# A change to a kernel

A Trainium2 kernel in raw Bass. Each change is traced through the code before it is run; then its result is given, and at the end why.

## The inputs

The reference program's inputs, by name, type and shape:

~~~text
L0_attn_x: float32 [8, 512, 128]
L0_attn_W_in: float32 [128, 1056]
L0_attn_A_log: float32 [32]
L0_attn_dt_bias: float32 [32]
L0_attn_B_norm_bias: float32 [1, 64]
L0_attn_C_norm_bias: float32 [1, 64]
L0_attn_W_out: float32 [256, 128]
L0_ffn_W_r: float32 [128, 128]
L0_ffn_W_k: float32 [128, 128]
L0_ffn_W_v: float32 [128, 128]
L0_ffn_mu_r: float32 [128]
L0_ffn_mu_k: float32 [128]
~~~

## The kernel

This version passes the check below. Parts that the changes do not touch are left out, as marked.

~~~python
from contextlib import ExitStack
import numpy as np
import concourse.bass as bass
from concourse import mybir
F32 = mybir.dt.float32
F32R = mybir.dt.float32r
I32 = mybir.dt.int32
ALU = mybir.AluOpType
ACT = mybir.ActivationFunctionType
AX_X = mybir.AxisListType.X
B, T, D = 8, 512, 128
L = 64
NC_ = T // L
NQ = B // 2
NT = NC_ * NQ
H, P, R, N = 32, 8, 2, 64
DI = H * P
G3 = R + 1
O_BC, O_Z, O_X, O_S = 0, G3 * N, G3 * N + DI, G3 * N + DI + DI * R
NS = 3 * H
# ... lines 21 to 24 left out
SCALE2_INV = float(N * R)
# ... lines 26 to 38 left out
CONSTS = ["ident", "centring", "shift", "edge", "masks", "tri", "ones", "centre", "other", "late", "early", "hot"]
def constants():
    k, m = np.arange(128)[:, None], np.arange(128)[None, :]
    same, kl, ml = k // L == m // L, k % L, m % L
    mid = L // 2 - 1
    mats = {
# ... lines 45 to 52 left out
        "late": ~same & (kl > mid),
        "early": ~same & (kl <= mid),
        "hot": (kl == m) & (m < L),
# ... lines 56 to 59 left out
def build(nc, x, w_in, a_log, dt_bias, bc_bias, w_out, w_r, w_k, w_v, mu, consts, out, force_general=False):
    ctx = ExitStack()
    with ctx:
# ... lines 63 to 70 left out
        def wait_past(eng, semaphore, value):
            if not isinstance(value, int) or value > 0:
                eng.wait_ge(semaphore, value)
# ... lines 74 to 112 left out
        w_s = sb("w_s", 128, NS)
        rsn = sb("rsn", 128, 2)
        one = sb("one", 128, 1)
        def ps(n):
            return ctx.enter_context(nc.psum_tensor(f"bank{n}", [128, 512], F32))
        bank = [ps(n) for n in range(4)]
# ... lines 119 to 130 stand in the diff
        s_x = [sem(f"x_loaded{c}") for c in range(NC_)]
        s_w, s_wp = sem("w_scalars_loaded"), sem("w_in_loaded")
        s_w2 = sem("other_weights_loaded")
        s_a, s_dtb = sem("a_log_loaded"), sem("dt_bias_loaded")
        s_c, s_c2 = sem("identity_loaded"), sem("consts_loaded")
        s_ones = sem("fills_done")
# ... lines 137 to 144 left out
        TURN_BANKS, SCALAR_BANKS, W_BANKS = (0, 1, 4, 5), (2, 3, 7), (6, 0)
# ... lines 146 to 150 left out
        t_turn = [sem(f"table_turns{j}") for j in range(2)]
# ... lines 152 to 162 left out
        def within(n):
            return not isinstance(n, int) or 0 <= n < NT
# ... lines 165 to 170 left out
        def half(h):
            return slice(64 * h, 64 * h + 64)
        def carries(i):
            return not isinstance(i, int) or i < NT - NQ
# ... lines 175 to 184 left out
        zs = sb("zs", 128, NQ, DI)
        junk = sb("junk", 128, G3 * N)
        junk_y = sb("junk_y", 128, DI)
        junk_o = sb("junk_o", 128, D)
        msb = sb("msb", 128, 2, R)
        mse = sb("mse", 128, R)
        rb = sb("rb", 128, 2, R)
        wx = sb("wx", 128, 2, 2, H * R)
        x1 = sb("x1", 128, 2, DI * R)
        xg = sb("xg", 128, 2, DI * R)
        bt = sb("bt", 128, 2, 2, 128)
        sg = sb("sg", 128, 2, R, L)
        st = sb("st", 128, NQ, DI)
        sp = sb("sp", 128, DI)
        y = sb("y", 128, 2, DI)
        yt = sb("yt", 128, 2, 128)
        oh = sb("oh", 128, 128)
        xk = sb("xk", 128, DI * R)
        fk = sb("fk", 128, H)
        sk = sb("sk", 128, DI)
        yk = sb("yk", 128, DI)
        names = ("x_hi x_lo zbc_ps x_ps bc_ready rotated bc_turned rs_now x_silu z_silu sq_done mse_ready rb_ready w_ready "
                 "zec_ready x1_ready xg_ready t_ps t_sb sg_ps sg_ready p_ps p_added st_ready inter_ps y_ps y_ready ysq_done "
                 "yt_ps yt_sb o_ps o_sb st_zero weights").split()
        S = {n: sem(n) for n in names}
        G = {n: sem("g_" + n) for n in ("oh x1k fk_ps fk_sb s1 y_ps yk p_ps st zero own".split())}
# ... lines 211 to 225 left out
        cnames = ("x1 stats agg mom pow norm_bias normed tr_ps tr_sb carried shifted k_ps k_relu k_act r_ps th "
                  "v_ps f stats3 res outv").split()
        C = {n: sem("c_" + n) for n in cnames}
# ... lines 229 to 234 left out
        def tiles_in(c):
            return slice(c * NQ, c * NQ + NQ)
# ... lines 237 to 240 left out
        def tiles_in(u):
            return slice(lo(u), hi(u))
        def slot(i):
            return i // NQ % 2 * NQ + i % NQ
        def slots(u):
            return slice(slot(lo(u)), slot(hi(u) - 1) + 1)
        def columns(u):
            return slice(slots(u).start * 128, slots(u).stop * 128)
        def sequences(u):
            return slice(2 * slots(u).start, 2 * slots(u).stop)
# ... lines 251 to 260 left out
        rounds = []
        for c in range(2, NC_ + 1):
            rounds.append((column2(lo(c - 2)), column2(lo(c - 2)) + (2 * NQ if c >= 4 else NQ), c - 2, c - 4))
        for u2, u3 in ((7, -1), (8, -1), (-1, 5), (-1, 6), (-1, 7), (-1, 8)):
            first, n = (column2(lo(u2)), n_of(u2)) if u2 >= 0 else (column3(lo(u3)), n_of(u3))
            rounds.append((first, first + n, u2, u3))
        def round2(u):
            return [r[2] for r in rounds].index(u)
        def round3(u):
            return [r[3] for r in rounds].index(u)
        def last_use(k):
            for j in range(k - 1, -1, -1):
                if rounds[j][0] < rounds[k][1] and rounds[k][0] < rounds[j][1]:
                    return j + 1, hi(rounds[j][2]), hi(rounds[j][3])
            return 0, 0, 0
        def aggregated(k):
            return sum(r[1] - r[0] for r in rounds[:k + 1])
# ... lines 278 to 303 left out
        def _(pool):
# ... lines 305 to 310 left out
            nc.gpsimd.memset(st[:], 0.0).then_inc(S["st_zero"], 1)
# ... lines 312 to 326 left out
            late_t = slice(SPLIT_AT, NT)
# ... lines 328 to 339 left out
            def early(n, par):
# ... lines 341 to 343 left out
                nc.gpsimd.tensor_tensor(mse[:], msb[:, par], of_tile(eps_all, n).broadcast_to([128, R]), ALU.add)\
                    .then_inc(S["mse_ready"], 1)
                pool.wait_ge(S["mse_ready"], n + 1)
                nc.gpsimd.tensor_tensor(rb[:, par], mse[:], halfn[:, 0:R], ALU.pow).then_inc(S["rb_ready"], 1)
            def token_factors(n, par):
# ... lines 349 to 353 left out
                nc.gpsimd.tensor_tensor(wx[:, par].rearrange("p a (h r) -> p (a h) r", r=R),
                                        w2_of(n).unsqueeze(2).broadcast_to([128, 2 * H, R]),
                                        rb[:, par].unsqueeze(1).broadcast_to([128, 2 * H, R]),
                                        ALU.mult).then_inc(S["w_ready"], 1)
            def decayed_z(n, q):
                pool.wait_ge(S["z_silu"], n + 1)
                nc.gpsimd.tensor_tensor(zs[:, q].rearrange("p (h e) -> p h e", e=P),
                                        zs[:, q].rearrange("p (h e) -> p h e", e=P),
                                        at(ec_all, n).unsqueeze(2).broadcast_to([128, H, P]),
                                        ALU.mult).then_inc(S["zec_ready"], 1)
            def state(i, q):
                pool.wait_ge(S["p_added"], i + 1)
                pool.wait_ge(S["inter_ps"], i + 1)
                nc.gpsimd.tensor_tensor(st[:, q].rearrange("p (h e) -> p h e", e=P),
# ... lines 368 to 374 left out
            def rstd(k):
                used, n2, n3 = last_use(k)
                pool.wait_ge(C["mom"], k + 1)
                wait_past(pool, C["norm_bias"], used)
                wait_past(pool, C["normed"], n2)
                wait_past(pool, C["res"], n3)
                t = slice(rounds[k][0], rounds[k][1])
                nc.gpsimd.tensor_tensor(frs[:, t], fmo[:, t], halfn[:, 0:t.stop - t.start], ALU.pow).then_inc(C["pow"], 1)
# ... lines 383 to 390 left out
            def pool_outputs(u, part):
                pool.wait_ge(C["norm_bias"], round3(u) + 1)
                pool.wait_ge(C["outv"], lo(u) + part.start)
                for i in range(lo(u), hi(u))[part]:
                    pool.wait_ge(C["res"], i + 1)
                    nc.gpsimd.tensor_scalar(o_all[:, i], o_all[:, i], fnb[:, column3(i):column3(i) + 1], None,
                                            ALU.add).then_inc(C["outv"], 1)
            def ffn(n):
                c, q = divmod(n, NQ)
                if q == 0 and valid(c - 2):
                    rstd(c - 2)
                if q == 1 and valid(c - 2):
                    carry(c - 2)
                if q == 2 and valid(c - 1):
                    factors(c - 1)
            def last_ffn():
# ... lines 407 to 421 stand in the diff
                    lower_part(n + 3, (q + 3) % 2)
                ffn(n)
                if within(n + 2):
                    early(n + 2, q % 2)
                if within(n + 2):
                    token_factors(n + 2, q % 2)
                    decayed_z(n + 2, (q + 2) % NQ)
                if within(n) and not general and carries(n):
                    state(n, q)
# ... lines 431 to 444 left out
        def _(act):
# ... lines 446 to 455 left out
            def evacuate(n):
                act.wait_ge(a_tr, n + 1)
                nc.scalar.activation(xnT_all[:, 4 * n:4 * n + 4], bank[TURN_BANKS[n % 4]][:], ACT.Copy).then_inc(a_ev, 1)
            def tanh_lam(k):
                act.wait_ge(a_scaled, 2 * (k + 1))
                t = slice(k * AK, k * AK + AK)
# ... lines 462 to 467 left out
            nc.scalar.activation(w_s[:], bank[6][:, 0:NS], ACT.Copy).then_inc(s_ws, 1)
# ... lines 469 to 473 left out
            for j in range(2):
                act.wait_ge(s_wc, j + 1)
                nc.scalar.activation(w_hi[:, 480 * j:480 * j + 480], bank[W_BANKS[j]][:, 0:480], ACT.Copy).then_inc(s_whi, 1)
# ... lines 477 to 487 left out
            for j in range(2):
                act.wait_ge(p_cum, 1 + j)
                nc.scalar.activation(ec_all[:, 16 * j:16 * j + 16].rearrange("p t h -> p (t h)"), bank[CUM_BANKS[j]][:],
                                     ACT.Exp, scale=flag[:, 0:1]).then_inc(s2, 1)
                nc.scalar.activation(eg_all[:, 16 * j:16 * j + 16].rearrange("p t h -> p (t h)"), bank[CUM_BANKS[j]][:],
# ... lines 493 to 495 left out
            for j in range(2):
                act.wait_ge(p_decay, 1 + j)
                nc.scalar.activation(flat(f_all)[:, 512 * j:512 * j + 512], bank[DECAY_BANKS[j]][:], ACT.Exp).then_inc(s2, 1)
            act.wait_ge(s_warm, 1)
            nc.scalar.activation(halfpi[:, 1:2], halfpi[:, 0:1], ACT.Silu).then_inc(s2, 1)
            def cos_sin(j, t, slots=range(4)):
                act.wait_ge(t_turn[j], TURN_STEPS)
# ... lines 503 to 507 left out
            cos_sin(0, slice(0, NQ))
            def squares(n, par):
# ... lines 510 to 514 left out
                for r in range(R):
                    cols = slice(2 * r * N, (2 * r + 1) * N)
                    nc.scalar.activation(junk[:, cols], bank[0][:, cols], ACT.Square,
                                         scale=float(N) ** -0.5, accum_out=msb[:, par, r:r + 1])
                nc.scalar.activation(junk[:, N:2 * N], bank[0][:, N:2 * N], ACT.Square, scale=float(N) ** -0.5,
# ... lines 520 to 526 left out
            def z_gate(n, q):
                act.wait_ge(S["rs_now"], n + 1)
                if not isinstance(n, int) or n >= NQ:
                    act.wait_ge(S["y_ready"], n - NQ + 1)
                nc.scalar.activation(zs[:, q], bank[0][:, O_Z:O_Z + DI], ACT.Silu, scale=rsn[:, q % 2:q % 2 + 1])\
                    .then_inc(S["z_silu"], 1)
            def turned(n, par):
                act.wait_ge(S["t_ps"], n + 1)
                nc.scalar.activation(bt[:, par].rearrange("p g m -> p (g m)"), t_ps, ACT.Copy).then_inc(S["t_sb"], 1)
# ... lines 536 to 539 left out
            def late_ysq(i, par):
                act.wait_ge(S["ysq_done"], i)
                act.wait_ge(S["y_ready"], i + 1)
                nc.scalar.activation(junk_y[:], y[:, par], ACT.Square, scale=float(DI) ** -0.5,
# ... lines 544 to 550 left out
            def empty_ffn_bank(n):
                c, q = divmod(n, NQ)
                if q == 0 and valid(c - 3):
                    k_relu(c - 3)
# ... lines 555 to 558 left out
            def step(n, q):
                if within(n - 2):
                    late_o(n - 2)
                if within(n + 1):
                    x_gate(n + 1, (q + 1) % 2)
                    turned(n + 1, (q + 1) % 2)
                if within(n + 3) and not (isinstance(n, int) and n + 3 < 2):
                    copy_in(n + 3, (q + 3) % 2)
                empty_ffn_bank(n)
                if within(n - 1):
                    late_yt(n - 1)
                if within(n + 2):
# ... lines 571 to 573 left out
                if within(n - 1):
                    late_ysq(n - 1, (q + 1) % 2)
            def normed(u, part=slice(0, NQ)):
# ... lines 577 to 587 left out
            def turned_x(u):
# ... lines 589 to 594 left out
                nc.scalar.activation(prevT[:, b, 1:], x_t[:, :, 0:L - 1], ACT.Copy).then_inc(C["shifted"], 1)
            def k_relu(u):
                act.wait_ge(C["k_ps"], u + 1)
                wait_past(act, C["v_ps"], ahead(u) + 1)
                nc.scalar.activation(ka[:, columns(u)], ffn_bank("k", u)[:, 0:n_of(u) * 128], ACT.Relu)\
                    .then_inc(C["k_relu"], 1)
            def k_square(u):
                act.wait_ge(C["k_relu"], u + 1)
                nc.scalar.activation(ka[:, columns(u)], ka[:, columns(u)], ACT.Square).then_inc(C["k_act"], 1)
            def outputs(u):
                act.wait_ge(C["norm_bias"], round3(u) + 1)
                act.wait_ge(C["outv"], lo(u))
                for i in range(lo(u), hi(u)):
                    act.wait_ge(C["res"], i + 1)
                    nc.scalar.activation(o_all[:, i], o_all[:, i], ACT.Identity,
                                         bias=fnb[:, column3(i):column3(i) + 1]).then_inc(C["outv"], 1)
            def last_ffn():
                late_o(NT - 2)
                normed(6, slice(0, 2))
                late_yt(NT - 1)
                late_ysq(NT - 1, 1)
                normed(6, slice(2, 4))
                late_o(NT - 1)
                k_relu(5)
# ... lines 619 to 622 left out
                k_relu(6)
                k_square(6)
                turned_x(7)
                normed(8)
                gate_r(6)
                k_relu(7)
                k_square(7)
                turned_x(8)
                gate_r(7)
# ... lines 632 to 637 stand in the diff
            def ffn(n):
                c, q = divmod(n, NQ)
                if q == 0 and valid(c - 3):
                    k_square(c - 3)
                if q == 1 and valid(c - 2):
                    normed(c - 2)
                if q == 2 and valid(c - 4):
                    outputs(c - 4)
            act.wait_ge(S["st_zero"], 2)
            for n in range(-2, NT):
                step(n, n % NQ)
                ffn(n)
                if n < 0:
                    cos_sin(0, slice(NQ, NT // 2), range(2 * n + 4, 2 * n + 6))
                elif 0 < n < NQ:
                    cos_sin(1, slice(NT // 2, NT), ((0, 1), (2,), (3,))[n - 1])
            last_ffn()
        @block.tensor
        def _(pe):
            pe.wait_ge(s_c, 16)
            pe.wait_ge(s_w, 16)
            nc.tensor.matmul(bank[6][:, 0:NS], c_("centring"), w_sb[:, O_S:], start=True, stop=True).then_inc(s_ws, 1)
            def turn_x(n):
                pe.wait_ge(s_x[n], 32)
                wait_past(pe, a_ev, n - 3)
                for t in range(4 * n, 4 * n + 4):
                    mm = nc.tensor.transpose(bank[TURN_BANKS[n % 4]][:, (t % 4) * 128:(t % 4) * 128 + 128], x_all[:, t],
                                             c_("ident"))
                mm.then_inc(a_tr, 1)
            def project_scalars(n):
                pe.wait_ge(a_ev, n + 1)
                wait_past(pe, a_scaled, n - 2)
                for t in range(4 * n, 4 * n + 4):
                    mm = nc.tensor.matmul(bank[SCALAR_BANKS[n % 3]][:, (t % 4) * NS:(t % 4) * NS + NS], xnT_all[:, t], w_s[:],
                                          start=True, stop=True)
                mm.then_inc(a_mm, 1)
            def centre_w(j):
                pe.wait_ge(s_wp, 16)
                nc.tensor.matmul(bank[W_BANKS[j]][:, 0:480], c_("centring"), w_sb[:, 480 * j:480 * j + 480], start=True,
# ... lines 677 to 687 left out
            def project_bc(n, par):
# ... lines 689 to 691 left out
                for k, (a, b) in enumerate(parts):
                    mm = nc.tensor.matmul(zbc_ps[:, 0:O_X], a[:, par], b[:, 0:O_X], start=(k == 0), stop=(k == 2))
                mm.then_inc(S["zbc_ps"], 1)
            def project_x(n, par):
# ... lines 696 to 698 left out
                for k, (a, b) in enumerate(parts):
                    mm = nc.tensor.matmul(x_ps[:], a[:, par], b[:, O_X:O_S], start=(k == 0), stop=(k == 2))
                mm.then_inc(S["x_ps"], 1)
# ... lines 702 to 708 left out
            def decay_sums(j):
                pe.wait_ge(t_la, 1 + j)
                nc.tensor.matmul(bank[CUM_BANKS[j]][:], c_("centre"), lf[:, 512 * j:512 * j + 512], start=True,
# ... lines 712 to 714 left out
            def decay_to_next(j):
                w = 512 if j == 0 else 512 - E
                nc.tensor.matmul(bank[DECAY_BANKS[j]][:], c_("late"), lf[:, 512 * j:512 * j + 512], start=True, stop=False)
                nc.tensor.matmul(bank[DECAY_BANKS[j]][:, 0:w], c_("early"), lf[:, 512 * j + E:512 * j + E + w], start=False,
                                 stop=True).then_inc(p_decay, 1)
            def angle_sums(j):
                pe.wait_ge(t_th, 1 + j)
                nc.tensor.matmul(bank[ANGLE_BANKS[j]][:], c_("tri"), mt[:, 512 * j:512 * j + 512], start=True, stop=False)
                pe.wait_ge(t_pre, NC_ // 2 * (1 + j))
                nc.tensor.matmul(bank[ANGLE_BANKS[j]][:], c_("ones"), pre[:, 512 * j:512 * j + 512], start=False,
                                 stop=True).then_inc(p_ang, 1)
            bf, gf = flat(b_all), flat(g_all)
            def next_factors(j):
# ... lines 728 to 732 left out
                nc.tensor.matmul(bank[NEXT_BANKS[j]][:], c_("shift"), bf[:, 512 * j:512 * j + 512], start=True, stop=False)
                nc.tensor.matmul(bank[NEXT_BANKS[j]][:, 0:w], c_("edge"), bf[:, 512 * j + E:512 * j + E + w], start=False,
                                 stop=False)
                nc.tensor.matmul(bank[NEXT_BANKS[j]][:], c_("ident"), gf[:, 512 * j:512 * j + 512], start=False,
# ... lines 737 to 739 left out
            decay_sums(1)
            decay_to_next(0)
            decay_to_next(1)
            next_factors(0)
            angle_sums(1)
            next_factors(1)
# ... lines 746 to 751 stand in the diff
                mm.then_inc(S["t_ps"], 1)
            def score(n, par, general):
                pe.wait_ge(S["t_sb"], n + 1)
                pe.wait_ge(S["sg_ready"], n)
                if general:
# ... lines 757 to 764 stand in the diff
            def rx(buf, r):
                return buf.rearrange("p (h r e) -> p r h e", r=R, e=P)[:, r]
            def new_state(r, q, x):
                for h in range(2):
                    mm = nc.tensor.matmul(p_ps[half(1 - h)], turned_bc[half(h), q, 2 * r], rx(x, r)[half(h)],
                                          start=(r == 0), stop=(r == R - 1))
# ... lines 771 to 809 stand in the diff
                def token(t):
                    n = i * L + t
                    pe.wait_ge(G["oh"], n + 1)
                    wait_past(pe, G["fk_sb"], n)
                    wait_past(pe, G["st"], n)
                    nc.tensor.matmul(fk_ps, oh[:], s_all[:, i, 0:H], start=True, stop=True)\
                        .then_inc(G["fk_ps"], 1)
                    pe.wait_ge(G["s1"], n + 1)
                    wait_past(pe, G["yk"], n)
                    gate()
                    from_state(par, sk[:], True).then_inc(G["y_ps"], 1)
                    pe.wait_ge(G["x1k"], n + 1)
                    wait_past(pe, G["st"], n)
                    gate()
                    for r in range(R):
                        mm = new_state(r, q, xk[:])
                    mm.then_inc(G["p_ps"], 1)
                pe.wait_ge(S["sg_ready"], i + 1)
# ... lines 828 to 833 stand in the diff
                pe.wait_ge(S["yt_sb"], i)
# ... lines 835 to 841 stand in the diff
                pe.wait_ge(S["o_sb"], i)
                for k in range(2):
                    mm = nc.tensor.transpose(yt_ps[:, k * 128:k * 128 + 128], y[:, par, k * 128:k * 128 + 128],
                                             c_("ident"))
                mm.then_inc(S["yt_ps"], 1)
            def y_out(i):
# ... lines 848 to 850 left out
                for k in range(2):
                    mm = nc.tensor.matmul(o_ps, yt[:, k], wo_sb[:, k], start=(k == 0), stop=(k == 1))
                mm.then_inc(S["o_ps"], 1)
            cur = curT[:].rearrange("p b l -> p (b l)")
            prev = prevT[:].rearrange("p b l -> p (b l)")
            def turn_normed(u):
                pe.wait_ge(C["normed"], hi(u))
                if u == 0:
# ... lines 859 to 867 stand in the diff
                for k, i in enumerate(range(lo(u), hi(u))):
                    mm = nc.tensor.transpose(ffn_bank("t", u)[:, k * 128:k * 128 + 128], xn2[:, slot(i)], c_("ident"))
                mm.then_inc(C["tr_ps"], 1)
            def project_k(u, general, part=(0, 1)):
                pe.wait_ge(C["tr_sb"], u + 1)
                if u == 0:
# ... lines 874 to 881 stand in the diff
                if 0 in part:
                    pe.wait_ge(C["shifted"], u + 1)
                    nc.tensor.matmul(k_ps, w_cur[:, 0], cur[:, columns(u)], start=True, stop=False)
                if 1 in part:
                    pe.wait_ge(C["carried"], chunk_of(u) + 1)
                    nc.tensor.matmul(k_ps, w_prev[:, 0], prev[:, columns(u)], start=False, stop=True)\
                        .then_inc(C["k_ps"], 1)
            def project_r(u):
                pe.wait_ge(C["tr_sb"], u + 1)
                pe.wait_ge(C["shifted"], u + 1)
                pe.wait_ge(C["carried"], chunk_of(u) + 1)
                if u < 5:
                    pe.wait_ge(C["k_relu"], u + 1)
                elif u == 5:
                    pe.wait_ge(S["bc_ready"], NT)
                    pe.wait_ge(S["z_silu"], NT)
                elif u == 6:
                    pe.wait_ge(C["th"], 6)
                elif u == 7:
                    pe.wait_ge(S["y_ready"], NT)
                else:
                    pe.wait_ge(C["th"], 8)
                for k, i in enumerate(range(lo(u), hi(u))):
                    r_ps, at_i = ffn_bank("r", u)[:, k * D:k * D + D], slice(slot(i) * 128, slot(i) * 128 + 128)
                    nc.tensor.matmul(r_ps, cur[:, at_i], w_cur[:, 1], start=True, stop=False)
                    mm = nc.tensor.matmul(r_ps, prev[:, at_i], w_prev[:, 1], start=False, stop=True)
                mm.then_inc(C["r_ps"], 1)
            def project_v(u):
                pe.wait_ge(C["k_act"], u + 1)
                if u < 5:
                    pe.wait_ge(C["th"], u + 1)
# ... lines 913 to 919 stand in the diff
                    pe.wait_ge(C["k_relu"], 7)
                for k, i in enumerate(range(lo(u), hi(u))):
                    mm = nc.tensor.matmul(ffn_bank("v", u)[:, k * D:k * D + D], ka[:, slot(i) * 128:slot(i) * 128 + 128],
                                          wv_half[:], start=True, stop=True)
                mm.then_inc(C["v_ps"], 1)
            def last_ffn(general):
# ... lines 926 to 950 left out
                    turn_normed(c - 2)
                if q == 3 and valid(c - 2):
                    project_k(c - 2, general)
            def step(n, general):
                q, par, other = n % NQ, n % 2, (n + 1) % 2
                if 0 < n + 1 < NT:
# ... lines 957 to 970 stand in the diff
                    y_out(n - 1)
                if n < NT - 1:
                    ffn(n, general)
            def tiles(general):
                for n in range(-1, NT):
                    step(n, general)
# ... lines 977 to 987 left out
        def _(dve):
            vec = nc.vector
            def first_stats(k):
# ... lines 991 to 997 left out
                vec.tensor_tensor(mo[:, 1], st8[:, :, 2], st8[:, :, 5], ALU.add).then_inc(a_mo, 1)
# ... lines 999 to 1001 left out
                vec.scalar_tensor_tensor(out=mo[:, 3], in0=mo[:, 2], scalar=float(D // 4), in1=mo[:, 1], op0=ALU.mult,
                                         op1=ALU.add).then_inc(a_mo, 1)
                dve.wait_ge(a_mo, base + 4)
                vec.tensor_scalar(eps_all[:, k * AK:k * AK + AK], mo[:, 3], 1.0 / D, float(EPS_LN), ALU.mult, ALU.add)\
                    .then_inc(a_mo, 1)
            def scaled(k):
                dve.wait_ge(a_rs, k + 1)
                for n in (2 * k, 2 * k + 1):
                    t = slice(4 * n, 4 * n + 4)
                    dve.wait_ge(a_mm, n + 1)
                    vec.tensor_tensor(s_all[:, t], bank[SCALAR_BANKS[n % 3]][:, 0:4 * NS].rearrange("p (t s) -> p t s", t=4),
                                      rs_all[:, t].unsqueeze(2).broadcast_to([128, 4, NS]), ALU.mult).then_inc(a_scaled, 1)
                t = slice(k * AK, k * AK + AK)
                dve.wait_ge(a_scaled, 2 * k + 2)
                vec.tensor_tensor(dt_all[:, t], s_all[:, t, 0:H], dtb_sb[:].unsqueeze(1).broadcast_to([128, AK, H]),
                                  ALU.add).then_inc(a_dt, 1)
# ... lines 1018 to 1033 left out
            for j in range(2):
                dve.wait_ge(s_whi, j + 1)
                cols = slice(480 * j, 480 * j + 480)
                vec.tensor_tensor(w_lo[:, cols], bank[W_BANKS[j]][:, 0:480], w_hi[:, cols].bitcast(F32), ALU.subtract)\
                    .then_inc(s_split, 1)
            tiles_of = lambda j: slice(16 * j, 16 * j + 16)
            vec.memset(pre3[:, 0:NQ], 0.0).then_inc(t_pre, 1)
            for j in range(2):
                dve.wait_ge(a_exp, 2 * j + 2)
                dt = dt_all[:, tiles_of(j)]
                vec.tensor_scalar(dt, dt, 1e9, 1.0, ALU.min, ALU.add).then_inc(t_min, 1)
            dve.wait_ge(a_tanh, NT // AK)
            vec.tensor_scalar(b_all[:], b_all[:], 0.5, 0.5, ALU.mult, ALU.add).then_inc(t_sig, 1)
# ... lines 1047 to 1055 left out
            def thetas(j):
                t = tiles_of(j)
                vec.tensor_reduce(mdt[:, t], dt_all[:, t], AX_X, ALU.add).then_inc(t_mdt, 1)
# ... lines 1059 to 1063 left out
                for c in range(max(1, NC_ // 2 * j), NC_ // 2 * (1 + j)):
                    dve.wait_ge(t_pre, c)
                    vec.tensor_tensor(pre3[:, NQ * c:NQ * c + NQ], pre3[:, NQ * c - NQ:NQ * c],
                                      th_all[:, NQ * c - NQ:NQ * c], ALU.add).then_inc(t_pre, 1)
            def first_factors():
                t = slice(0, SPLIT_AT)
# ... lines 1070 to 1073 left out
            def whole_turns(j):
# ... lines 1075 to 1077 left out
                vec.tensor_scalar(tf, bank[ANGLE_BANKS[j]][:], float(1 / (2 * np.pi)), MAGIC, ALU.mult, ALU.add).then_inc(t_turn[j], 1)
                dve.wait_ge(t_turn[j], 1)
                vec.tensor_scalar(tf, tf, MAGIC, None, ALU.subtract).then_inc(t_turn[j], 1)
                dve.wait_ge(t_turn[j], 2)
                vec.scalar_tensor_tensor(out=af, in0=tf, scalar=-TWO_PI_HI, in1=bank[ANGLE_BANKS[j]][:], op0=ALU.mult,
                                         op1=ALU.add).then_inc(t_turn[j], 1)
            def sine_cosine_angles(j):
                tf, af = flat(turns)[:, cols_of(j)], flat(ang)[:, cols_of(j)]
                dve.wait_ge(t_turn[j], 3)
                vec.scalar_tensor_tensor(out=af, in0=tf, scalar=-TWO_PI_LO, in1=af, op0=ALU.mult, op1=ALU.add)\
                    .then_inc(t_turn[j], 1)
                dve.wait_ge(t_turn[j], 4)
                vec.tensor_scalar(flat(ang_in)[:, cols_of(j)], af, -PI_IN, PI_IN, ALU.max, ALU.min).then_inc(t_turn[j], 1)
                vec.scalar_tensor_tensor(out=tf, in0=af, scalar=-1.0, in1=af, op0=ALU.mult, op1=ALU.max)\
                    .then_inc(t_turn[j], 1)
            cols_of = lambda j: slice(512 * j, 512 * j + 512)
# ... lines 1094 to 1101 left out
            vec.tensor_reduce(wo_mean[:], wo_sb[:], AX_X, ALU.add).then_inc(s_wo, 1)
            def token_weights(j):
# ... lines 1104 to 1106 left out
                vec.tensor_tensor(w2_all[:, t, 0], bank[NEXT_BANKS[j]][:].rearrange("p (t h) -> p t h", h=H), eg_all[:, t],
# ... lines 1108 to 1111 left out
            def mixing_weights():
                dve.wait_ge(s_w2, 16 * 6)
                vec.tensor_scalar(one_less_mu[:], mu_sb[:], -1.0, 1.0, ALU.mult, ALU.add).then_inc(s_mix, 1)
# ... lines 1115 to 1123 left out
            def rotations(n, q):
# ... lines 1125 to 1130 left out
                vec.tensor_tensor(turned_bc[:, q].rearrange("p g (j n) -> p g j n", j=2), rot[:, :, 0], rot[:, :, 1],
                                  ALU.add).then_inc(S["bc_turned"], 1)
            def weighted_x(n, par, a):
# ... lines 1134 to 1136 left out
                vec.tensor_tensor((x1, xg)[a][:, par].rearrange("p (a e) -> p a e", e=P),
                                  x_ps[:].rearrange("p (a e) -> p a e", e=P),
                                  wx[:, par, a].unsqueeze(2).broadcast_to([128, H * R, P]),
                                  ALU.mult).then_inc(S[("x1_ready", "xg_ready")[a]], 1)
            def mask(n):
                dve.wait_ge(S["sg_ps"], n + 1)
                vec.tensor_tensor(sg[:], scores.unsqueeze(1).broadcast_to([128, 2, R, L]),
                                  c_("masks").rearrange("p (a m) -> p a m", a=2).unsqueeze(2)
                                  .broadcast_to([128, 2, R, L]), ALU.mult).then_inc(S["sg_ready"], 1)
            def state(i, q):
                dve.wait_ge(S["p_ps"], i + 1)
                dve.wait_ge(S["sg_ps"], i + 2)
                dve.wait_ge(S["st_ready"], i)
                vec.tensor_tensor(sp[:], p_ps, st[:, q], ALU.add).then_inc(S["p_added"], 1)
            def gated_y(n, q, par, general):
                dve.wait_ge(S["y_ps"], n + 1)
                dve.wait_ge(S["zec_ready"], n + 1)
                if not isinstance(n, int) or n >= 2:
# ... lines 1155 to 1163 stand in the diff
                vec.memset(yk[:], 0.0).then_inc(G["zero"], 1)
                def token(t):
                    n = i * L + t
                    hot = cm[:, CONSTS.index("hot"), bass.ds(t, 1) if not isinstance(t, int) else slice(t, t + 1)]
                    wait_past(dve, G["fk_ps"], n)
                    vec.tensor_scalar(oh[:], c_("other"), hot, None, ALU.mult).then_inc(G["oh"], 1)
                    wait_past(dve, G["p_ps"], n)
                    vec.tensor_scalar(xk[:], x1[:, par], hot, None, ALU.mult).then_inc(G["x1k"], 1)
                    dve.wait_ge(G["fk_ps"], n + 1)
                    vec.tensor_copy(fk[:], fk_ps).then_inc(G["fk_sb"], 1)
                    dve.wait_ge(G["fk_sb"], n + 1)
                    wait_past(dve, G["st"], n)
                    wait_past(dve, G["y_ps"], n)
                    vec.tensor_tensor(sk[:].rearrange("p (h e) -> p h e", e=P), st[:, q].rearrange("p (h e) -> p h e", e=P),
                                      fk[:].unsqueeze(2).broadcast_to([128, H, P]), ALU.mult).then_inc(G["s1"], 1)
# ... lines 1179 to 1185 stand in the diff
                    vec.tensor_tensor(st[:, q], p_ps, sk[:], ALU.add).then_inc(G["st"], 1)
                steps(dve, L, token, first=1 if isinstance(i, int) and i == 0 else 0)
                dve.wait_ge(G["yk"], (i + 1) * L)
            def factor_terms(u):
                t = tiles_in(u)
                dve.wait_ge(S["o_sb"], hi(u))
                dve.wait_ge(S["ysq_done"], hi(u))
                vec.scalar_tensor_tensor(out=tokc[:, 1, t], in0=ysq_all[:, t, 0], scalar=EPS_LN, in1=osq_all[:, t, 0],
                                         op0=ALU.mult, op1=ALU.add).then_inc(fac_v, 1)
                vec.tensor_tensor(tokc[:, 2, t], csq_all[:, t, 0], eps_all[:, t], ALU.add).then_inc(fac_v, 1)
                dve.wait_ge(fac_v, FAC_STEPS * u + 2)
                vec.scalar_tensor_tensor(out=tokc[:, 6, t], in0=tokc[:, 2, t], scalar=EPS_LN * EPS_RMS * SCALE2_INV,
                                         in1=tokc[:, 1, t], op0=ALU.mult, op1=ALU.add).then_inc(fac_v, 1)
            def residual(u):
                dve.wait_ge(fac_p, u + 1)
                for i in range(lo(u), hi(u)):
                    vec.scalar_tensor_tensor(out=x_all[:, i], in0=o_all[:, i], scalar=tokc[:, 7, i:i + 1],
                                             in1=x_all[:, i], op0=ALU.mult, op1=ALU.add).then_inc(C["x1"], 1)
            def stats2(u):
                for i in range(lo(u), hi(u)):
                    dve.wait_ge(C["x1"], i + 1)
                    vec.bn_stats(fst[:, column2(i)], x_all[:, i]).then_inc(C["stats"], 1)
            def moments(k):
                used, n2, n3 = last_use(k)
                wait_past(dve, C["norm_bias"], used)
                wait_past(dve, C["pow"], used)
                wait_past(dve, C["stats"], hi(rounds[k][2]))
                wait_past(dve, C["stats3"], hi(rounds[k][3]))
                t = slice(rounds[k][0], rounds[k][1])
                for j in range(t.start, t.stop):
                    vec.bn_aggr(fag[:, j], fst[:, j]).then_inc(C["agg"], 1)
                dve.wait_ge(C["agg"], aggregated(k))
                vec.tensor_scalar(fmo[:, t], fag[:, t, 1], EPS_LN, None, ALU.add).then_inc(C["mom"], 1)
            def norm_biases(k):
                used, n2, n3 = last_use(k)
                dve.wait_ge(C["pow"], k + 1)
                wait_past(dve, C["normed"], n2)
                wait_past(dve, C["outv"], n3)
                t = slice(rounds[k][0], rounds[k][1])
                vec.scalar_tensor_tensor(out=fnb[:, t], in0=fag[:, t, 0], scalar=-1.0, in1=frs[:, t], op0=ALU.mult,
                                         op1=ALU.mult).then_inc(C["norm_bias"], 1)
            def gated_v(u):
# ... lines 1228 to 1230 left out
                for k, i in enumerate(range(lo(u), hi(u))):
                    vec.scalar_tensor_tensor(out=ff[:, slot(i)], in0=th[:, slot(i)], scalar=1.0,
                                             in1=ffn_bank("v", u)[:, k * D:k * D + D],
                                             op0=ALU.add, op1=ALU.mult).then_inc(C["f"], 1)
            def stats3(u):
                for i in range(lo(u), hi(u)):
                    dve.wait_ge(C["f"], i + 1)
                    vec.bn_stats(fst[:, column3(i)], ff[:, slot(i)]).then_inc(C["stats3"], 1)
            def last_residual(u):
                dve.wait_ge(C["pow"], round3(u) + 1)
                dve.wait_ge(C["x1"], hi(u))
                for i in range(lo(u), hi(u)):
                    vec.scalar_tensor_tensor(out=o_all[:, i], in0=ff[:, slot(i)], scalar=frs[:, column3(i):column3(i) + 1],
                                             in1=x_all[:, i], op0=ALU.mult, op1=ALU.add).then_inc(C["res"], 1)
            def ffn(n):
                c, q = divmod(n, NQ)
                if q == 0 and valid(c - 2):
                    moments(c - 2)
                if q == 1 and valid(c - 2):
                    norm_biases(c - 2)
                if q == 1 and valid(c - 4):
                    last_residual(c - 4)
                if q == 2 and valid(c - 1):
                    factor_terms(c - 1)
                if q == 2 and valid(c - 3):
                    gated_v(c - 3)
                    stats3(c - 3)
                if q == 3 and 0 <= c - 1 < NC_ - 2:
                    residual(c - 1)
                    stats2(c - 1)
            def last_ffn(general):
                stats2(6)
                moments(6)
                factor_terms(7)
                if general:
# ... lines 1266 to 1277 stand in the diff
                gated_v(5)
                norm_biases(8)
                stats3(5)
                moments(9)
                gated_v(6)
                norm_biases(9)
                last_residual(5)
# ... lines 1285 to 1299 stand in the diff
                if within(n - 1):
                    if general:
                        tokens_general(n - 1, (q - 1) % NQ, (q + 1) % 2)
                    gated_y(n - 1, (q - 1) % NQ, (q + 1) % 2, general)
                    if not general and carries(n - 1):
                        state(n - 1, (q - 1) % NQ)
                if within(n):
                    mask(n)
                ffn(n)
                if within(n + 1):
                    weighted_x(n + 1, (q + 1) % 2, 0)
                if within(n + 2) and not (isinstance(n, int) and n == -2):
                    biased(n + 2)
                if within(n + 1):
                    weighted_x(n + 1, (q + 1) % 2, 1)
                if within(n + 2):
# ... lines 1316 to 1343 left out
def kernel(L0_attn_x, L0_attn_W_in, L0_attn_A_log, L0_attn_dt_bias, L0_attn_B_norm_bias, L0_attn_C_norm_bias,
# ... lines 1345 to 1348 left out
    z, xr, bcw, rest = w[:, :DI], w[:, DI:DI + DI * R], w[:, DI * (1 + R):DI * (1 + R) + G3 * N], w[:, -NS:]
    bb, cb = np.asarray(L0_attn_B_norm_bias).reshape(-1), np.asarray(L0_attn_C_norm_bias).reshape(-1)
    arrays = {
        "x": np.asarray(L0_attn_x),
        "w_in": np.concatenate([bcw[:, 0:N], bcw[:, R * N:], bcw[:, N:R * N], z, xr, rest], axis=1),
# ... lines 1354 to 1370 left out
~~~

## The check

Each version is built for the chip and then run in the instruction-level simulator with its race detector on. The run must end, and the outputs must be finite and agree with the reference within bounds. A version can fail by a data race, a semaphore race, a deadlock, NaN or inf, wrong values, a read of memory that it has not written, or a refusal by the build. The simulator fills memory that was never written with NaN and refuses most reads of bytes that still belong to an earlier tile.

## Change 1, to the kernel above

~~~diff
--- before.py
+++ after.py
@@ -119,12 +119,12 @@
         pair = ctx.enter_context(nc.psum_tensor("pair", [128, R, 512], F32))
         bank += [pair[:, r, :] for r in range(R)] + [ps(n) for n in range(6, 8)]
         zbc_ps, x_ps = bank[0], bank[1]
-        t_ps = bank[2][:, 0:DI]
+        t_ps = bank[5][:, 0:DI]
         yt_ps, o_ps, fk_ps = bank[3][:, 0:DI], bank[3][:, DI:DI + D], bank[3][:, DI + D:DI + D + H]
         p_ps, scores = bank[4][:, 0:DI], pair[:, :, DI:DI + L]
-        y_ps, ffn_ps = bank[6][:, 0:DI], bank[7]
+        y_ps, ffn_ps = (bank[6][:, 0:DI], bank[2][:, 0:DI]), bank[7]
         def ffn_bank(name, u):
-            late = {5: (7, 7, 0, 1), 6: (7, 2, 0, 7), 7: (4, 5, 6, 3), 8: (4, 5, 6, 2)}
+            late = {5: (7, 7, 0, 1), 6: (5, 2, 0, 7), 7: (4, 5, 6, 3), 8: (4, 5, 6, 2)}
             return bank[late[u]["tkrv".index(name)]] if u in late else ffn_ps
         def c_(name):
             return cm[:, CONSTS.index(name), :]
@@ -407,15 +407,12 @@
                 rstd(6)
                 carry(6)
                 factors(7)
-                pool_outputs(4, slice(0, 2))
                 rstd(7)
-                pool_outputs(4, slice(2, 4))
                 factors(8)
                 carry(7)
                 rstd(8)
-                rstd(9)
-                pool_outputs(5, slice(0, 4))
-                for k in range(10, len(rounds)):
+                pool_outputs(4, slice(0, 4))
+                for k in range(9, len(rounds)):
                     rstd(k)
             def step(n, q, general):
                 if within(n + 3) and not (isinstance(n, int) and n + 3 < 2):
@@ -632,6 +629,7 @@
                 k_relu(8)
                 k_square(8)
                 gate_r(8)
+                outputs(5)
                 outputs(6)
                 outputs(7)
                 outputs(8)
@@ -746,6 +744,7 @@
             def turn(n, q):
                 pe.wait_ge(S["bc_turned"], n + 1)
                 pe.wait_ge(S["t_sb"], n)
+                pe.wait_ge(S["sg_ready"], n)
                 for k in range(2):
                     mm = nc.tensor.transpose(t_ps[:, 128 * k:128 * k + 128],
                                              turned_bc[:, q, k:k + 2].rearrange("p g n -> p (g n)"), c_("ident"))
@@ -757,8 +756,9 @@
                     wait_past(pe, G["st"], n * L)
                 else:
                     wait_past(pe, S["p_ps"], min(n, NT - NQ))
-                for r in range(R):
-                    for h in range(2):
+                for crossed in (1, 0):
+                    for r in range(R):
+                        h = (r + crossed) % 2
                         mm = nc.tensor.matmul(scores[half(h), r], bt[half(r), par, r, half(h)],
                                               bt[half(r), par, 1 - r, half(h)], start=True, stop=True)
                 mm.then_inc(S["sg_ps"], 1)
@@ -771,39 +771,47 @@
                 return mm
             def from_state(par, state, stop):
                 for h in range(2):
-                    mm = nc.tensor.matmul(y_ps[half(h)], bt[half(1 - h), par, h, half(h)], state[half(1 - h)], start=True,
+                    mm = nc.tensor.matmul(y_ps[par][half(h)], bt[half(1 - h), par, h, half(h)], state[half(1 - h)],
+                                          start=True, stop=stop)
+                return mm
+            def within_chunk(par, a, r, x, start, stop):
+                for h in range(2):
+                    mm = nc.tensor.matmul(y_ps[par][half(h)], sg[half(h), a, r], rx(x, r)[half(h)], start=start,
                                           stop=stop)
                 return mm
-            def within_chunk(a, r, x, start, stop):
-                for h in range(2):
-                    mm = nc.tensor.matmul(y_ps[half(h)], sg[half(h), a, r], rx(x, r)[half(h)], start=start,
-                                          stop=stop)
-                return mm
-            def state_part(n, q, par):
+            def state_part(n):
                 if n >= NQ:
                     pe.wait_ge(S["st_ready"], n - NQ + 1)
                 else:
                     pe.wait_ge(S["st_zero"], 2)
+                    pe.wait_ge(t_turn[1], 3)
                 pe.wait_ge(S["t_sb"], n + 1)
-                pe.wait_ge(S["y_ready"], n)
-                from_state(par, st[:, q], False).then_inc(S["inter_ps"], 1)
+                wait_past(pe, S["y_ready"], n - 1)
+                from_state(n % 2, st[:, n % NQ], False).then_inc(S["inter_ps"], 1)
             def mix(n, q, par):
-                if n < NQ:
-                    pe.wait_ge(t_turn[1], 3)
+                def earlier_tokens(r):
+                    within_chunk(par, 0, r, x1[:, par], start=False, stop=False)
+                def own_token(r):
+                    return within_chunk(par, 1, r, xg[:, par], start=False, stop=(r == R - 1))
+                def next_state(r):
+                    if carries(n):
+                        mm = new_state(r, q, x1[:, par])
+                        if r == R - 1:
+                            mm.then_inc(S["p_ps"], 1)
                 pe.wait_ge(S["inter_ps"], n + 1)
                 pe.wait_ge(S["x1_ready"], n + 1)
+                pe.wait_ge(S["y_ready"], n)
                 pe.wait_ge(S["sg_ready"], n + 1)
                 pe.wait_ge(S["p_added"], min(n, NT - NQ))
-                for r in range(R):
-                    within_chunk(0, r, x1[:, par], start=False, stop=False)
-                    if carries(n):
-                        mm = new_state(r, q, x1[:, par])
-                if carries(n):
-                    mm.then_inc(S["p_ps"], 1)
+                earlier_tokens(0)
+                next_state(0)
+                earlier_tokens(1)
+                next_state(1)
                 pe.wait_ge(S["xg_ready"], n + 1)
-                for r in range(R):
-                    mm = within_chunk(1, r, xg[:, par], start=False, stop=(r == R - 1))
-                mm.then_inc(S["y_ps"], 1)
+                own_token(0)
+                if n + 1 < NT:
+                    state_part(n + 1)
+                own_token(1).then_inc(S["y_ps"], 1)
             def mix_general(i, q, par):
                 def gate():
                     nc.tensor.matmul(scores[:, 1, 0:1], c_("ident"), one[:], start=True, stop=True)
@@ -828,6 +836,7 @@
                 pe.wait_ge(S["x1_ready"], i + 1)
                 pe.wait_ge(S["xg_ready"], i + 1)
                 pe.wait_ge(S["y_ready"], i)
+                pe.wait_ge(S["t_sb"], min(i + 2, NT))
                 wait_past(pe, G["st"], i * L)
                 if i == 0:
                     pe.wait_ge(t_turn[1], 3)
@@ -835,7 +844,7 @@
                 steps(pe, L, token, first=1 if i == 0 else 0)
                 pe.wait_ge(G["yk"], (i + 1) * L)
                 for r in range(R):
-                    mm = within_chunk(1, r, xg[:, par], start=(r == 0), stop=(r == R - 1))
+                    mm = within_chunk(par, 1, r, xg[:, par], start=(r == 0), stop=(r == R - 1))
                 mm.then_inc(S["y_ps"], 1)
             def y_turn(i, par):
                 pe.wait_ge(S["y_ready"], i + 1)
@@ -859,9 +868,7 @@
                     pe.wait_ge(S["weights"], 4)
                 elif u < 6:
                     pe.wait_ge(C["f"], hi(u - 1))
-                elif u == 6:
-                    pe.wait_ge(C["k_relu"], 6)
-                elif u == 7:
+                elif u < 8:
                     pe.wait_ge(S["sg_ready"], NT)
                 else:
                     pe.wait_ge(C["shifted"], 8)
@@ -874,8 +881,9 @@
                     pe.wait_ge(s_mix, 6)
                 elif u == 6:
                     pe.wait_ge(S["t_sb"], NT)
+                    pe.wait_ge(S["y_ready"], NT)
                 elif u == 7:
-                    pe.wait_ge(S["sg_ready"], NT)
+                    pe.wait_ge(C["shifted"], 7)
                 elif u == 8:
                     pe.wait_ge(C["k_relu"], 8)
                 k_ps = ffn_bank("k", u)[:, 0:n_of(u) * 128]
@@ -913,7 +921,7 @@
                 elif u == 5:
                     pe.wait_ge(S["xg_ready"], NT)
                 elif u == 6:
-                    pe.wait_ge(C["shifted"], 7)
+                    pe.wait_ge(C["k_relu"], 6)
                 elif u == 7:
                     pe.wait_ge(S["o_sb"], NT)
                 else:
@@ -957,14 +965,14 @@
                     project_x(n + 1, other)
                 if n + 1 < NT:
                     turn(n + 1, (n + 1) % NQ)
-                if within(n) and not general:
-                    state_part(n, q, par)
                 if n + 2 < NT:
                     project_bc(n + 2, par)
                 if within(n - 1):
                     y_turn(n - 1, other)
                 if within(n):
                     (mix_general if general else mix)(n, q, par)
+                elif not general:
+                    state_part(0)
                 if n + 1 < NT:
                     score(n + 1, other, general)
                 if within(n - 1):
@@ -1155,9 +1163,9 @@
                     dve.wait_ge(S["yt_ps"], n - 1)
                     dve.wait_ge(S["ysq_done"], n - 1)
                 if general:
-                    vec.tensor_tensor(yk[:], y_ps, yk[:], ALU.add).then_inc(G["own"], 1)
+                    vec.tensor_tensor(yk[:], y_ps[par], yk[:], ALU.add).then_inc(G["own"], 1)
                     dve.wait_ge(G["own"], n + 1)
-                vec.tensor_tensor(y[:, par], yk[:] if general else y_ps, zs[:, q], ALU.mult).then_inc(S["y_ready"], 1)
+                vec.tensor_tensor(y[:, par], yk[:] if general else y_ps[par], zs[:, q], ALU.mult).then_inc(S["y_ready"], 1)
             def tokens_general(i, q, par):
                 dve.wait_ge(S["y_ready"], i)
                 dve.wait_ge(S["x1_ready"], i + 1)
@@ -1179,7 +1187,7 @@
                     dve.wait_ge(G["y_ps"], n + 1)
                     wait_past(dve, G["yk"], n)
                     dve.wait_ge(G["zero"], i + 1)
-                    vec.scalar_tensor_tensor(out=yk[:], in0=y_ps, scalar=hot, in1=yk[:], op0=ALU.mult,
+                    vec.scalar_tensor_tensor(out=yk[:], in0=y_ps[par], scalar=hot, in1=yk[:], op0=ALU.mult,
                                              op1=ALU.add).then_inc(G["yk"], 1)
                     dve.wait_ge(G["p_ps"], n + 1)
                     dve.wait_ge(G["s1"], n + 1)
@@ -1266,12 +1274,12 @@
                     tokens_general(NT - 1, NQ - 1, 1)
                 gated_y(NT - 1, NQ - 1, 1, general)
                 norm_biases(6)
-                last_residual(4)
                 residual(7)
                 stats2(7)
                 moments(7)
+                last_residual(4)
+                factor_terms(8)
                 norm_biases(7)
-                factor_terms(8)
                 residual(8)
                 stats2(8)
                 moments(8)
@@ -1285,15 +1293,15 @@
                 stats3(6)
                 moments(10)
                 gated_v(7)
-                norm_biases(10)
-                last_residual(6)
                 stats3(7)
                 moments(11)
                 gated_v(8)
+                stats3(8)
+                moments(12)
+                norm_biases(10)
+                last_residual(6)
                 norm_biases(11)
                 last_residual(7)
-                stats3(8)
-                moments(12)
                 norm_biases(12)
                 last_residual(8)
             def step(n, q, general):
~~~

### Trace

1. Hunks in order.
- PSUM map: `t_ps` moves from bank 2 to bank 5; `y_ps` becomes the pair (bank 6, bank 2); the `t` bank of unit 6 goes from 7 to 5.
- Pool tail: one `pool_outputs(4, slice(0, 4))` after `rstd(8)`; `pool_outputs(5, ...)` is gone.
- ACT tail: `outputs(5)` is added.
- `turn`: a new wait `sg_ready >= n`.
- `score`: the order of the four matmuls changes.
- `from_state`, `within_chunk`, `state_part`, `mix`: banks by parity; `state_part(n + 1)` moves inside `mix(n)`.
- `mix_general`: a new `t_sb` wait.
- `turn_normed`, `project_k`, `project_v`: new waits for late banks.
- PE step: `state_part(0)` runs at n = -1.
- DVE: `y_ps[par]`; the tail is reordered.

2. Bank 5 now holds `t_ps` in columns 0:256 and `scores[:, 1]` in 256:320. Can `turn(n+1)` write bank 5 while `mask(n)` reads it? The new wait in `turn(n+1)` is `sg_ready >= n+1`, so `mask(n)` has finished. Can `score(n+1)` write while ACT reads `t_ps`? `pe.wait_ge(S["t_sb"], n + 1)` with n+1 gives n+2, which follows `turned(n+1)`. `mask(n+1)` waits for `sg_ps`, hence follows that read too. Between `turn(n+1)` and `score(n+1)`, `mix(n)` writes banks 4, 6 and 2, not 5. In the general branch `gate()` writes bank 5; the added `t_sb >= min(i + 2, NT)` closes it, and `sg_ready >= i + 1` covers the mask.

3. Does the new wait cycle? For n = 5, `turn(6)` in PE step 5 needs `mask(5)`. DVE step 5 first runs `gated_y(4)`, which needs `y_ps` 5 from `mix(4)`, and `state(4)`, which needs `sg_ps` 6 from `score(5)`; both are in PE step 4. `bc_turned >= 7` comes from DVE step 4, where `rotations(n + 2)` is placed, earlier in that queue. For n = -1, `turn(0)` waits for 0. No cycle appears.

4. First write of bank 5: `turn(0)` instead of `score(0)`, both in PE step -1. Could a preparation read of bank 5 still be open? The bank tuples CUM, DECAY, ANGLE and NEXT are left out. ACT's reads of the decay banks precede `cos_sin(0, ...)` in its FIFO, and `turn(0)` needs `bc_turned`, the rotated values. `ANGLE_BANKS[1]` cannot sensibly be 4 or 5, since the passing `score(0)` wrote those with no `t_turn[1]` wait, nor 2, which the old `turn(0)` wrote unguarded. No printed line shows a conflict; a residual doubt is on the NEXT banks.

5. `y_ps` by parity. `mix(n)` waits for `y_ready >= n`, then `state_part(n+1)` clears and writes the other bank, last read by `gated_y(n-1)`: `wait_past(pe, S["y_ready"], n - 1)` with n+1 asks for n. For n = 0, `state_part(1)` opens bank 2; n = 1 reopens bank 6 after `y_ready >= 1`. At n = 31, `if n + 1 < NT` skips. `gated_y(n)` uses par = n % 2: in DVE step n the argument is `(q + 1) % 2`, the parity of n-1, and 1 for tile 31. These agree.

6. Could the start in `state_part(n+1)` break the open group of `mix(n)`? The Trainium skill's PSUM page has a first matmul clear written bits over its own 2 KiB bank and quadrants only. The open group is in bank 6 or 2 and the new one in the other bank, so `own_token(1)` still accumulates. The `p_ps` group in bank 4 has no `score` start between `next_state(0)` and `next_state(1)`. `state(n)` reads bank 4, and the next PE write there, in `mix(n+1)`, waits for `p_added >= n+1`.

7. `score` order: crossed 1 gives (r,h) = (0,1), (1,0); crossed 0 gives (0,0), (1,1). All four blocks are covered. Row tile r writes bank 4+r, so different row tiles never share a bank. The increment sits on the last matmul; the TensorE page says matmuls complete in program order, so `sg_ps` covers all four.

8. `bt`: `turned(n+2)` overwrites parity n after `turn(n+2)`, which is queued after `score(n)` and `from_state(n)`. `st`: `state_part(n+1)` waits for `st_ready >= n - 2`, i.e. the state written for tile n-3, same slot. Pool's `inter_ps >= i+1` still protects that read; the count runs one ahead, harmless for a greater-or-equal wait.

9. `state_part(0)` now waits for `t_turn[1] >= 3` in PE step -1, ahead of `score(0)`. Could `whole_turns(1)` sit behind `mask(0)` on DVE? That would deadlock, but its call is in left-out lines. If it comes before DVE step 0 it closes: DVE step -1's inputs need `project_bc(1)`, which is queued before `state_part(0)`. No printed line places it later.

10. Late banks. `t_6` in bank 5 waits for `sg_ready >= 32`: the last mask, and transitively the last `turned`. `k_7` in bank 5 waits for `shifted >= 7`, and its `tr_sb >= 8` also follows ACT's evacuation of `t_6`. `k_6` in bank 2 waits for `y_ready >= 32`, since tile 31 uses bank 2; `gated_y(31)` precedes any use of unit 6's products. `v_6` in bank 7 follows `t_5` and `k_5`; `k_relu >= 6` closes the reader. `v_8` in bank 2 keeps `k_relu >= 7`. `r_7` in bank 6 keeps `y_ready >= 32`.

11. Tail rounds: k=6 is (6, 4), 7 is u2=7, 8 is u2=8, 9 to 12 are u3=5 to 8. Pool reaches `rstd(8)` needing `moments(8)`, then `pool_outputs(4)`, needing `norm_bias >= 7`, `outv >= 16` and `res` up to 20. DVE runs `last_residual(4)` after `moments(7)`, so this is met. `rstd(9)` follows, letting `norm_biases(9)` and `last_residual(5)` run. `residual(8)` has its terms because `factor_terms(8)` precedes it; that waits for ACT's `late_o(31)`, which depends on `norm_biases(6)`, already issued.

12. `outputs(5)` on ACT waits for `norm_bias >= 10`, `outv >= 20`, `res` 21 to 24. ACT reaches it after `gate_r(8)`. Does a DVE instruction need `outv` 24 first? With columns alternating by chunk, round 11 reuses round 9's columns, so `norm_biases(11)` may wait for `outv >= 24`; it stands after `gated_v(8)`, and nothing in ACT's path to `gate_r(8)` shows a need of it. `outv` 16 to 20 comes from Pool and the rest from ACT after its wait, so two engines never race on the count.

13. Moving `stats3(8)` and `moments(12)` ahead of `norm_biases(10)`: under that column layout, the overlap is with round 9, whose `norm_bias` 10 is already issued. `gated_v(8)` precedes `last_residual(6)`; chunk 7 uses slots 4 to 7 and unit 6 uses 0 to 3, so `ff` is not overwritten. Its own waits are left out.

14. Weighing: no fault on the printed lines. The riskiest new access is `t_ps` sharing bank 5 with the scores; `pe.wait_ge(S["sg_ready"], n)` in `turn` and the `t_sb` wait in `score` close it. Remaining doubt is start-up order (steps 4 and 9). The forecast is a pass.

Verdict before the run: it passes the check (chance of passing: 77 in 100).

### Result

The version passed the check. It also gave the right result on a Trainium2 chip.

## Why change 1 passed

A near version failed with a data race:

~~~text
PsumBankConflict: PSUM bank conflict (core 0): PE WRITE(bank6) and the earlier PE WRITE(bank6) both use PSUM bank 6, partitions 0-31, and nothing orders them: the earlier instruction is PE instruction #117 and engine PE is only synchronized with PE instructions through #105. PSUM collision: two Tensor Engine matmuls from different row tiles (stationary operands at SBUF partitions 0 and 64, tiling mode 64x64) write the same PSUM bank quadrant (partitions 0-63 and 0-63) without ordering. The PE array runs different row tiles of one tiling mode concurrently; on trn2 this is NRT error 1004 (PSUM_COLLISION) at 4 or more fp32 columns per matmul and silently wrong sums at 1-2 columns.
[cut]
~~~

From that version to this one:

~~~diff
--- before.py
+++ after.py
@@ -120,8 +120,8 @@
         bank += [pair[:, r, :] for r in range(R)] + [ps(n) for n in range(6, 8)]
         zbc_ps, x_ps = bank[0], bank[1]
-        t_ps = bank[2][:, 0:DI]
+        t_ps = bank[5][:, 0:DI]
         yt_ps, o_ps, fk_ps = bank[3][:, 0:DI], bank[3][:, DI:DI + D], bank[3][:, DI + D:DI + D + H]
         p_ps, scores = bank[4][:, 0:DI], pair[:, :, DI:DI + L]
-        y_ps, ffn_ps = [bank[6][:, DI * par:DI * par + DI] for par in range(2)], bank[7]
+        y_ps, ffn_ps = (bank[6][:, 0:DI], bank[2][:, 0:DI]), bank[7]
         def ffn_bank(name, u):
             late = {5: (7, 7, 0, 1), 6: (5, 2, 0, 7), 7: (4, 5, 6, 3), 8: (4, 5, 6, 2)}
@@ -745,4 +745,5 @@
                 pe.wait_ge(S["bc_turned"], n + 1)
                 pe.wait_ge(S["t_sb"], n)
+                pe.wait_ge(S["sg_ready"], n)
                 for k in range(2):
                     mm = nc.tensor.transpose(t_ps[:, 128 * k:128 * k + 128],
@@ -836,4 +837,5 @@
                 pe.wait_ge(S["xg_ready"], i + 1)
                 pe.wait_ge(S["y_ready"], i)
+                pe.wait_ge(S["t_sb"], min(i + 2, NT))
                 wait_past(pe, G["st"], i * L)
                 if i == 0:
@@ -880,4 +882,5 @@
                 elif u == 6:
                     pe.wait_ge(S["t_sb"], NT)
+                    pe.wait_ge(S["y_ready"], NT)
                 elif u == 7:
                     pe.wait_ge(C["shifted"], 7)
~~~

The easiest place to break was `state_part(n + 1)`, now issued between `own_token(0)` and `own_token(1)`. For one output half, `from_state` takes its stationary operand from `bt[half(1 - h), ...]`, while `within_chunk` takes it from `sg[half(h), a, r]`. These are different row tiles writing the same partitions.

Deciding rule: two TensorE writes from different row tiles of one tiling mode into one bank and quadrant need explicit ordering. The message states it, and the Trainium skill's PSUM page agrees; queue order is not enough.

The near version kept both parities in `bank[6][:, DI * par:DI * par + DI]`, so unordered writes met in bank 6. Its message names PE writes to bank 6 with stationary operands at partitions 0 and 64 and outputs on partitions 0-63; likely `own_token` of one tile and `from_state` of the next. The passing line `(bank[6][:, 0:DI], bank[2][:, 0:DI])` puts those two in different banks.

Reuse of one bank is ordered by `pe.wait_ge(S["inter_ps"], n + 1)` within a tile and `wait_past(pe, S["y_ready"], n - 1)` across tiles. In the kernel before the change, `pe.wait_ge(S["y_ready"], n)` in `state_part` kept the next tile's write behind the previous tile's.

By the PSUM page, the near version's shared bank would also let the new `start=True` clear the open group's written bits; not run separately.

The trace in hindsight. The forecast was right. Steps 5 and 6 decided it: alternate banks for `y_ps`, plus the `y_ready` wait before a bank is reopened. Step 6 used the separate banks only against cleared written bits. Step 7 applied the row-tile rule to `score` alone, so the collision of `from_state` with `within_chunk` was never examined, nor was the `inter_ps` wait that orders them within a tile. Step 14 named `t_ps` in bank 5 as riskiest, not the place where the near version failed.

Steps 3, 4, 9, 12 and 13 rested partly on left-out lines: the placing of `rotations`, the start-up bank tuples, the call of `whole_turns(1)`, and the column layout. The pass settles the start-up and tail doubts for the simulated run.

To carry over. When matmuls of the next tile are moved into an open PSUM accumulation, compare the stationary operands' start partitions as well as the output bank and quadrant. Different row tiles of one tiling mode that write the same quadrant need separate banks, a semaphore wait or an explicit drain, even on the one TensorE queue.
